# A change to a kernel

A Trainium2 kernel in raw Bass. Each change is traced through the code before it is run; then its result is given, and at the end why.

## The inputs

From the reference program:

~~~python
kernel_name = 'mk_recurrent_d1_jaxref_r4_e8a0e9'
~~~

The reference program's inputs, by name, type and shape:

~~~text
L0_attn_x: float32 [16, 512, 256]
L0_attn_w_in: float32 [768, 256]
L0_attn_b_in: float32 [768]
L0_attn_w_out: float32 [256, 256]
L0_attn_b_out: float32 [256]
L0_ffn_gate_w: float32 [8, 256]
L0_ffn_w_gate: float32 [8, 128, 256]
L0_ffn_w_up: float32 [8, 128, 256]
L0_ffn_w_down: float32 [8, 256, 128]
~~~

## The kernel

This version passes the check below. Parts that the changes do not touch are left out, as marked.

~~~python
from contextlib import ExitStack
import concourse.bass as bass
from concourse import mybir
ALU = mybir.AluOpType
ACT = mybir.ActivationFunctionType
F32 = mybir.dt.float32
F32R = mybir.dt.float32r
BF16 = mybir.dt.bfloat16
I32 = mybir.dt.int32
U32 = mybir.dt.uint32
AX_X = mybir.AxisListType.X
P = 128
NEG = -1e30
EPS = 1e-5
PRODUCTS = ((0, 0), (0, 1), (1, 0))
def build(nc, x, w_qkv_t, b_in, w_out_t, b_out, gate_t, w_gate_t, w_up_t, w_down_t, out):
    SEQS, T, D = x.shape
    E, _, I = w_gate_t.shape
    HEADS = 16
    HD = D // HEADS
    N = SEQS * T
    TILES = N // P
    QT = T // P
    DC = D // P
    UNIT_HEADS = HEADS // 2
    PAIRS = UNIT_HEADS // 2
    SCALE = 1.0 / HD ** 0.5
    FT = TILES + E
    FG = FT // 4
    ROWS = FT * P
    DUMP = ROWS
    assert (T, D, I, HD, QT, FT % 4) == (512, 256, 128, 16, 4, 0)
    x_g = x.rearrange("s (t p) d -> s p t d", p=P)
    out_g = out.rearrange("s (t p) d -> s p t d", p=P)
    xn_dram = nc.dram_tensor("xn_scratch", [SEQS, P, QT, D], F32).ap()
    sorted_dram = nc.dram_tensor("sorted_scratch", [ROWS + 2 * E * P, D], F32).ap()
    y_dram = nc.dram_tensor("expert_out_scratch", [ROWS, D], F32).ap()
    parts_dram = nc.dram_tensor("parts_scratch", [2, 4, P, T], F32).ap()
    max_dram = nc.dram_tensor("max_scratch", [2, UNIT_HEADS, T], F32).ap()
    with ExitStack() as ctx:
# ... lines 41 to 50 stand in the diff
        b_v = sb("b_v", [P, D])
        b_o = sb("b_o", [P, D])
        stage = sb("stage", [P, E * 3 * D])
        stage_qkv = stage[:, 0:DC * 3 * D].rearrange("p (c n) -> p c n", c=DC)
        stage_o = stage[:, DC * 3 * D:DC * 4 * D].rearrange("p (c n) -> p c n", c=DC)
        stage_gate = stage[:, DC * 4 * D:DC * (4 * D + E)].rearrange("p (c e) -> p c e", c=DC)
        w_qkv = sb("w_qkv", [P, 2, DC, 3 * D], F32R)
        w_o = sb("w_o", [P, 2, DC, D], F32R)
        w_gl = sb("w_gl", [P, 2, DC, E], F32R)
# ... lines 60 to 75 left out
        x_in = sb("x_in", [P, 2, QT, D])
# ... lines 77 to 80 left out
        xn = sb("xn", [P, 2, QT, D])
# ... lines 82 to 84 left out
        xt = [sb(f"xt{b}", [P, 2, DC, T], F32R) for b in range(2)]
        parts = sb("parts", [P, 4, T])
        stack = [sb(f"stack{c}", [P, 2, PAIRS, T], F32R) for c in range(2)]
        v_stage = scores_and_values[:].rearrange("p a n -> p (a n)").rearrange("p (t h d) -> p t h d", t=QT, d=HD)
        x_next = sb("x_next", [P, QT, D])
        v_aug = [sb(f"v_aug{c}", [P, QT, UNIT_HEADS, 32]) for c in range(2)]
        neg_max = sb("neg_max", [P, 2, QT, 4])
        max_parts = sb("max_parts", [P, QT, 4, 2])
        max_t = sb("max_t", [8, T])
        probs = stage[:, 0:16 * 3 * P].rearrange("p (r h q) -> p r h q", r=4, h=4)
        raw = sb("raw", [P, 4, T])
        recip = sb("recip", [P, HEADS])
        ctx_n = sb("ctx_n", [P, QT, HEADS, HD])
# ... lines 98 to 115 stand in the diff
            residual_ready y_gathered out_ready out_stored waits_passed""".split()
        sem = {name: ctx.enter_context(nc.semaphore(name)) for name in names}
        def carried(eng):
            eng.sem_inc(sem["waits_passed"], 1)
        def later(i, n):
            return not isinstance(i, int) or i >= n
        def product(dst, lhs, rhs, chunks, mm):
            todo = [(c, a, b) for c in range(chunks) for a, b in PRODUCTS]
            for n, (c, a, b) in enumerate(todo):
                last = mm(dst, lhs(a, c), rhs(b, c), start=(n == 0), stop=(n == len(todo) - 1))
            return last
# ... lines 127 to 154 left out
        def key_span(tile):
            lo, hi = max(0, tile - 1), min(QT - 1, tile + 1)
# ... lines 157 to 159 left out
        def _(sp):
# ... lines 161 to 169 left out
            def load_rows(i, b, first=False):
                if not first:
                    sp.wait_ge(sem["xn_done"], i - 1)
                    carried(sp)
                sp.dma_start(x_in[:, b], x_g[i]).then_inc(sem[f"x_loaded{b}"], 16)
            def store_rows(i, b):
                sp.wait_ge(sem["xn_done"], i + 1)
                carried(sp)
                sp.dma_start(xn_dram[i], xn[:, b]).then_inc(sem[f"xn_stored{b}"], 16)
# ... lines 179 to 194 left out
            sp.wait_ge(sem["xn_stored0"], 8 * SEQS)
            sp.wait_ge(sem["xn_stored1"], 8 * SEQS)
            sp.wait_ge(sem["rows_turned"], SEQS)
            sp.dma_start(xn[:, 0], xn_dram[0]).then_inc(sem["xn_again0"], 16)
            sp.dma_start(xn[:, 1], xn_dram[1]).then_inc(sem["xn_again1"], 16)
            with sp.Fori(1, SEQS // 2) as pair:
                for b in range(2):
                    sp.wait_ge(sem["scaled"], 2 * pair + b - 1)
                    carried(sp)
                    sp.dma_start(xn[:, b], xn_dram[2 * pair + b]).then_inc(sem[f"xn_again{b}"], 16)
            sp.wait_ge(sem["scattered0"], 8 * TILES)
            sp.wait_ge(sem["scattered1"], 8 * TILES)
# ... lines 207 to 228 stand in the diff
                sp.dma_start(max_dram[g], max_t[:]).then_inc(sem["max_written"], 16)
                sp.wait_ge(sem["max_written"], 16 * (2 * u + g + 1))
                carried(sp)
                src = max_dram[g].rearrange("(p j l) t -> j l p t", j=2, l=2)
                for j in range(2):
                    r = 64 * j + 3 * HD
                    sp.dma_start(stack[c][r:r + 2, 0, 2 * g:2 * g + 2, :].bitcast(F32),
                                 src[j]).then_inc(sem[f"m_ready{g}"], 16)
            def load_stack(u, g, c):
                src = parts_dram[c].rearrange("b (j d p) t -> j d b (p t)", j=2, d=HD)
                for j in range(2):
                    for t, blocks in enumerate((slice(1, 3), slice(0, 3, 2), slice(1, 4, 2))):
                        r = 64 * j + HD * t
                        dst = stack[c][r:r + HD, :, 2 * g:2 * g + 2, :].rearrange("d b p t -> d b (p t)").bitcast(F32)
                        sp.dma_start(dst, src[j][:, blocks, 2 * g * T:2 * (g + 1) * T]).then_inc(
                            sem[f"stack_ready{g}"], 16)
            sp.dma_start(x_next[:], xn_dram[0]).then_inc(sem["next_loaded"], 16)
            def step(i, c, has):
                u = has.u
                if has.load_next:
                    sp.wait_ge(sem["next_turned"], 2 * (i + 2))
                    carried(sp)
                    sp.dma_start(x_next[:], xn_dram[i + 2]).then_inc(sem["next_loaded"], 16)
                if has.maxima_end:
                    store_maxima(u, 1, c)
                if has.project:
                    sp.wait_ge(sem["parts_lo"], 2 * (u + 2) + 2)
                    carried(sp)
                    sp.dma_start(parts_dram[c].rearrange("b r t -> r b t"), parts[:]).then_inc(sem["parts_written"], 16)
# ... lines 258 to 278 left out
                if c == 1 and has.output:
                    sp.wait_ge(sem["out_ready"], 4 * i)
                    carried(sp)
                    sp.dma_start(out_g[i - 1], gated).then_inc(sem["out_stored"], 16)
                if c == 1 and has.probs:
                    sp.dma_start(xn[:, 0], xn_dram[i]).then_inc(sem["residual_loaded"], 16)
                    sp.dma_start(x_in[:, 0], x_g[i]).then_inc(sem["residual_loaded"], 16)
            attention(sp, step)
            sp.wait_ge(sem["out_stored"], 16 * SEQS)
        @block.gpsimd
        def _(pool):
# ... lines 290 to 296 stand in the diff
            g.affine_select(out=ident[:], in_=ident[:], compare_op=ALU.not_equal, fill=1.0, base=0,
# ... lines 298 to 306 stand in the diff
            g.iota(iota_f[:], pattern=[[1, FT]], base=0, channel_multiplier=0, allow_small_or_imprecise_dtypes=True)
            g.iota(small[:, 0], pattern=[[0, E]], base=0, channel_multiplier=1, allow_small_or_imprecise_dtypes=True)
# ... lines 309 to 322 stand in the diff
                    carried(pool)
                g.tensor_copy(pos4[:, b], position[:, bass.ds(i * 4, 4)]).then_inc(sem["pos_copied"], 1)
                pool.wait_ge(sem["pos_copied"], i + 1)
                carried(pool)
                pool.wait_ge(sem["scaled"], i + 1)
                carried(pool)
                for t in range(4):
                    g.indirect_dma_start(out=sorted_dram[:, :], out_offset=rows_at(pos4[:, b, t:t + 1]),
                                         in_=x_in[:, b, t, :], in_offset=None).then_inc(sem[f"scattered{b}"], 16)
            scatter(0, 0, first=True)
            scatter(1, 1, first=True)
            with pool.Fori(1, SEQS // 2) as pair:
# ... lines 335 to 341 stand in the diff
                    if has.probs:
                        item = n % 4
                        lo, span = key_span(item)
                        pool.wait_ge(sem["ex_done"], 32 * u + 4 * n + 4)
                        carried(pool)
                        if item > 0:
                            v = probs[:, item, :, 0:P]
                            last = g.affine_select(out=v, in_=v, compare_op=ALU.is_ge, fill=0.0, base=0,
# ... lines 350 to 355 left out
                    if n == 1 and has.maxima:
# ... lines 357 to 359 left out
                        if later(u if isinstance(i, int) else i, 1):
                            pool.wait_ge(sem["pv_done"], 8 * u)
# ... lines 362 to 365 left out
                    if c == 0 and n in (2, 3, 4, 5) and has.output:
# ... lines 367 to 369 left out
                        g.tensor_tensor(xn[:, 0, n - 2], xn[:, 0, n - 2], b_o[:], ALU.add).then_inc(
                            sem["residual_ready"], 1)
                    kind, t = OUTPUT_JOBS[c].get(n - 1, none) if n else ((OUTPUT_JOBS[0][7]) if c else none)
                    if kind == "out" and has.output:
                        pool.wait_ge(sem["gated_done"], 4 * (i - 1) + t + 1)
                        carried(pool)
                        g.tensor_tensor(gated[:, t], gated[:, t], x_in[:, 0, t], ALU.add).then_inc(sem["out_ready"], 1)
                    if c == 1 and n >= 6 and has.probs:
                        if n == 6:
# ... lines 379 to 382 left out
                            pool.wait_ge(sem["pos_copied"], SEQS + i + 1)
# ... lines 384 to 387 left out
                        for t in (0, 1) if n == 6 else (2, 3):
                            g.indirect_dma_start(out=y_in[:, t, :], out_offset=None, in_=y_dram[:, :],
                                                 in_offset=rows_at(pos4[:, 0, t:t + 1])).then_inc(sem["y_gathered"], 16)
            attention(pool, step)
        @block.scalar
        def _(act):
            a = nc.scalar
            def deviation(i, b):
                act.wait_ge(sem["stats_done"], i + 1)
                a.activation(sd[:, b, :], mv[:, b, :, 1], ACT.Sqrt, bias=eps_t[:]).then_inc(sem["sd_done"], 1)
            def rows_hi(i, b, first=False):
                act.wait_ge(sem["rows_turned"], i + 1)
# ... lines 400 to 419 stand in the diff
                return ps[:, b:b + 2, :].rearrange("p b (t n) -> p (b t) n", t=2)
            def experts_hi(k, first=False):
                act.wait_ge(sem["experts_turned"], k + 1)
                if not first:
                    act.wait_ge(sem["gu_done"], k)
                a.activation(xt[1][:, 0], ps[:, 0:2, :], ACT.Copy).then_inc(sem["experts_hi"], 1)
            def gate_tanh(k, first=False):
                act.wait_ge(sem["gu_done"], k + 1)
                if not first:
                    act.wait_ge(sem["hid_done"], k)
                a.activation(tanh_g, two_banks(2)[:, :, 0:I], ACT.Tanh, scale=0.5).then_inc(sem["tanh_g_done"], 1)
            def hid_hi(k, first=False):
                act.wait_ge(sem["hid_turned"], k + 1)
                if not first:
                    act.wait_ge(sem["y_done"], k)
                a.activation(hid_t[:, 0], ps[:, 4, :], ACT.Copy).then_inc(sem["hid_hi"], 1)
            def result_tanh(k, first=False):
                act.wait_ge(sem["y_done"], k + 1)
                if not first:
                    act.wait_ge(sem["y_ready"], k)
                a.activation(tanh_y, two_banks(5), ACT.Tanh, scale=0.5).then_inc(sem["tanh_y_done"], 1)
# ... lines 441 to 457 stand in the diff
            act.wait_ge(sem["small_loaded"], 96)
            def next_hi(job, ch):
                act.wait_ge(sem["next_turned"], job + 1)
                a.activation(xt[0][:, 0, ch], ps[:, 7, :], ACT.Copy).then_inc(sem["next_hi"], 1)
            next_hi(0, 0)
            next_hi(1, 1)
            def step(i, c, has):
                u = has.u
                def part_hi(n):
                    act.wait_ge(sem["proj_done"], 2 * (u + 2) + n + 1)
# ... lines 468 to 472 left out
                def exp(n, h):
                    lo, span = key_span(n % 4)
                    e = 4 * n + h
                    act.wait_ge(sem["st_done"], 32 * u + e + 1)
                    if h == 0 and (not isinstance(i, int) or 8 * u + n - 3 > 0):
                        act.wait_ge(sem["pv_done"], 8 * u + n - 3)
                    a.activation(probs[:, n % 4, h, 0:span * P], ps[:, 4 + e % 2, 0:span * P], ACT.Exp,
                                 scale=SCALE).then_inc(sem["ex_done"], 1)
                for n in range(8):
# ... lines 482 to 485 left out
                    if has.turn and n in (3, 4):
                        next_hi(2 * (i + 2) + n - 3, n - 3)
                    if has.probs:
# ... lines 489 to 494 stand in the diff
                        a.activation(ctx_t[:, 0], ps[:, 3, 0:DC * P].rearrange("p (c t) -> p c t", c=DC),
                                     ACT.Copy).then_inc(sem["ctx_hi"], 1)
                    if has.probs:
# ... lines 498 to 500 left out
        def _(dve):
            v = nc.vector
            links = [0]
            def link(ins):
                links[0] += 1
# ... lines 506 to 512 stand in the diff
                    v.memset(stack[c][r:r + 32, 1, :, :].bitcast(F32), 1.0)
            link(v.memset(small[:, 3], 0.0))
            def split(dst, src):
                link(v.tensor_copy(dst(0), src))
                return v.tensor_tensor(dst(1), src, dst(0).bitcast(F32), ALU.subtract)
            dve.wait_ge(sem["weights_loaded"], 48)
            split(lambda h: w_gl[:, h], stage_gate).then_inc(sem["weights_split"], 1)
            split(lambda h: w_qkv[:, h], stage_qkv).then_inc(sem["weights_split"], 1)
            split(lambda h: w_o[:, h], stage_o).then_inc(sem["weights_split"], 1)
            def statistics(i, b):
                dve.wait_ge(sem[f"x_loaded{b}"], 8 * (i - b) + 16)
                for t in range(QT):
                    last = v.bn_stats(bn[:, b, t], x_in[:, b, t])
                last.then_inc(sem["bn_done"], 1)
                dve.wait_ge(sem["bn_done"], i + 1)
                if not isinstance(i, int):
                    carried(dve)
                for t in range(QT):
                    last = v.bn_aggr(mv[:, b, t], bn[:, b, t])
                last.then_inc(sem["stats_done"], 1)
            def normalise(i, b, first=False):
                dve.wait_ge(sem["sd_done"], i + 1)
                v.reciprocal(rstd[:, b], sd[:, b]).then_inc(sem["rstd_done"], 1)
                dve.wait_ge(sem["rstd_done"], i + 1)
                if not first:
                    dve.wait_ge(sem[f"xn_stored{b}"], 8 * (i - b))
                    dve.wait_ge(sem["rows_turned"], i - 1)
                for t in range(QT):
                    last = v.tensor_scalar(xn[:, b, t], x_in[:, b, t], mv[:, b, t, 0:1], rstd[:, b, t:t + 1],
                                           ALU.subtract, ALU.mult)
                last.then_inc(sem["xn_done"], 1)
            def rows_lo(i, b):
                dve.wait_ge(sem["rows_hi"], i + 1)
# ... lines 546 to 574 stand in the diff
            dve.wait_ge(sem["routed"], 1)
            link(v.tensor_tensor(route_a, route_a, rev[:].unsqueeze(1).to_broadcast(tb), ALU.mult))
            link(v.reduce_max(cum[:, 0, :], route_a, AX_X))
# ... lines 578 to 581 left out
            link(v.tensor_scalar(weight[:], weight[:], 0.5, 0.5, ALU.mult, ALU.add))
# ... lines 583 to 588 left out
            count, tiles, ends, base = (small[:, n] for n in (4, 5, 6, 7))
# ... lines 590 to 622 left out
            def scale(i, b, first=False):
# ... lines 624 to 627 left out
                v.tensor_tensor(x_in[:, b], xn[:, b], w, ALU.mult).then_inc(sem["scaled"], 1)
# ... lines 629 to 631 left out
            split(lambda h: w_gu[:, h], stage[:, 0:E * DC * 2 * I]).then_inc(sem["weights_split"], 1)
            split(lambda h: w_dn[:, h], stage[:, E * DC * 2 * I:]).then_inc(sem["weights_split"], 1)
# ... lines 634 to 636 left out
            def two_banks(b):
                return ps[:, b:b + 2, :].rearrange("p b (t n) -> p (b t) n", t=2)
            def experts_lo(k):
                dve.wait_ge(sem["experts_hi"], k + 1)
                v.tensor_tensor(xt[1][:, 1], ps[:, 0:2, :], xt[1][:, 0].bitcast(F32), ALU.subtract).then_inc(
                    sem["experts_lo"], 1)
            def hid_lo(k):
                dve.wait_ge(sem["hid_hi"], k + 1)
                v.tensor_tensor(hid_t[:, 1], ps[:, 4, :], hid_t[:, 0].bitcast(F32), ALU.subtract).then_inc(sem["hid_lo"], 1)
            def gate(k, first=False):
                dve.wait_ge(sem["tanh_g_done"], k + 1)
                v.scalar_tensor_tensor(out=act_g, in0=tanh_g, scalar=1.0, in1=two_banks(2)[:, :, 0:I], op0=ALU.add,
                                       op1=ALU.mult).then_inc(sem["act_g_done"], 1)
                dve.wait_ge(sem["act_g_done"], k + 1)
                if not first:
# ... lines 652 to 662 stand in the diff
            experts_lo(1)
# ... lines 664 to 680 stand in the diff
                    sem["next_lo"], 1)
            next_lo(0, 0)
            next_lo(1, 1)
            def step(i, c, has):
                u = has.u
                def part_lo(n):
                    hi, lo = (1, 0) if n == 0 else (2, 3)
                    dve.wait_ge(sem["parts_hi"], 2 * (u + 2) + n + 1)
                    v.scalar_tensor_tensor(out=parts[:, lo].bitcast(F32R), in0=ps[:, 7, :],
                                           scalar=b_qk[:, 2 * n + c:2 * n + c + 1], in1=parts[:, hi], op0=ALU.add,
                                           op1=ALU.subtract).then_inc(sem["parts_lo"], 1)
                def stage_values(n):
# ... lines 693 to 696 left out
                    v.tensor_tensor(v_stage[:, 2 * n:2 * n + 2], ps[:, 7, :].rearrange("p (t h d) -> p t h d", t=2, d=HD),
                                    bias, ALU.add).then_inc(sem["v_staged"], 1)
                def split_maxima(w, g):
                    m = 2 * w + g
                    dve.wait_ge(sem["s_maxed"], 32 * w + 16 * g + 16)
                    if not isinstance(m, int) or m > 0:
                        dve.wait_ge(sem["max_turned"], m)
                    v.tensor_copy(max_parts[:, :, :, 0].bitcast(F32R), neg_max[:, g]).then_inc(sem["max_hi"], 1)
# ... lines 705 to 711 left out
                        dve.wait_ge(sem["max_written"], 16 * m)
                    v.tensor_copy(max_t[:], ps[0:8, 7, :]).then_inc(sem["max_evacuated"], 1)
                def row_max(n):
# ... lines 715 to 722 stand in the diff
                    if has.maxima_end and n == 1:
                        evacuate_maxima(u, 1)
                    if has.project and n == 2:
# ... lines 726 to 728 left out
                    if has.turn and n in (3, 4):
                        next_lo(2 * (i + 2) + n - 3, n - 3)
                    if has.maxima and n == 5:
                        evacuate_maxima(u + 1, 0)
# ... lines 733 to 743 stand in the diff
                        view = ps[:, 3, :].rearrange("p (h d) -> p h d", d=32)
                        dve.wait_ge(sem["raw_turned"], done + 1)
                        v.reciprocal(recip[:], view[:, :, HD]).then_inc(sem["recip_done"], 1)
                        dve.wait_ge(sem["recip_done"], done + 1)
                        if t == 0 and later(i, 2):
                            dve.wait_ge(sem["ctx_turned"], done)
                        v.tensor_tensor(ctx_n[:, t], view[:, :, 0:HD],
# ... lines 751 to 756 left out
                    if kind == "out" and has.output:
                        dve.wait_ge(sem["o_done"], done + 1)
                        dve.wait_ge(sem["residual_ready"], done + 1)
                        v.tensor_tensor(s_sum[:], ps[:, 3, 0:D], xn[:, 0, t], ALU.add).then_inc(sem["sum_done"], 1)
# ... lines 761 to 774 left out
            attention(dve, step)
        @block.tensor
# ... lines 777 to 783 stand in the diff
                    pe.wait_ge(sem["rows_lo"], i - 1)
                for c in range(DC):
                    for t in range(QT):
                        last = tr(ps[:, 2 * b + c, t * P:(t + 1) * P], xn[:, b, t, c * P:(c + 1) * P], ident[:])
                last.then_inc(sem["rows_turned"], 1)
# ... lines 789 to 835 stand in the diff
                last.then_inc(sem["gu_done"], 1)
            def back_turn(k, first=False):
                pe.wait_ge(sem["hid_done"], k + 1)
                if not first:
                    pe.wait_ge(sem["hid_lo"], k)
                for t in range(4):
# ... lines 842 to 870 stand in the diff
            def turn_next(job, ch):
                if ch == 0:
                    pe.wait_ge(sem["next_loaded"], 8 * (job + 2))
                for t in range(QT):
                    last = tr(ps[:, 7, t * P:(t + 1) * P], x_next[:, t, ch * P:(ch + 1) * P], ident[:])
                last.then_inc(sem["next_turned"], 1)
            turn_next(0, 0)
            pe.wait_ge(sem["next_lo"], 1)
            turn_next(1, 1)
            pe.wait_ge(sem["y_ready"], FG)
            def step(i, c, has):
                u = has.u
                def project(n):
                    off = n * D + c * P
                    product(ps[:, 7, :], lambda a, ch: w_qkv[:, a, ch, off:off + P],
                            lambda a, ch: xt[0][:, a, ch, :], DC, mm).then_inc(sem["proj_done"], 1)
# ... lines 887 to 897 left out
                def spare_job(n):
                    if has.project and n == 0:
                        if has.maxima_end:
                            pe.wait_ge(sem["max_evacuated"], 2 * u + 1)
                        if c == 0:
                            pe.wait_ge(sem["next_lo"], 2 * (i + 2))
# ... lines 904 to 928 left out
                        pe.wait_ge(sem["next_lo"], 2 * (i + 2) + 1)
# ... lines 930 to 934 left out
                            pe.wait_ge(sem["next_lo"], 2 * (i + 3))
# ... lines 936 to 940 left out
                def output_job(n):
# ... lines 942 to 947 left out
                            pe.wait_ge(sem["raw_done"], 4 * i)
# ... lines 949 to 954 left out
                        last.then_inc(sem["raw_turned"], 1)
# ... lines 956 to 964 left out
                    else:
                        pe.wait_ge(sem["ctx_lo"], done + 1)
                        product(ps[:, 3, 0:D], lambda a, ch: ctx_t[:, a, ch, :], lambda a, ch: w_o[:, a, ch, :], DC,
                                mm).then_inc(sem["o_done"], 1)
                def scores_t(n, h):
                    g, item = n // 4, n % 4
                    lo, span = key_span(item)
                    pair, j = 2 * g + h // 2, h % 2
# ... lines 973 to 978 left out
                    mm(ps[:, 4 + e % 2, 0:span * P], stack[c][r, 1, pair, item * P:(item + 1) * P],
                       stack[c][r, 0, pair, lo * P:(lo + span) * P], start=True, stop=True).then_inc(sem["st_done"], 1)
                def scores(n):
                    head, tile = n // 4, n % 4
                    pair, j = head // 2, head % 2
                    lo, span = key_span(tile)
                    if n % 16 == 0:
                        pe.wait_ge(sem[f"stack_ready{head // 4}"], 96 * (u + 2))
                    if not isinstance(i, int) or 32 * (u + 1) + n >= 3:
                        pe.wait_ge(sem["s_maxed"], 32 * (u + 1) + (n - 2 if n >= 2 else n - 1))
# ... lines 989 to 1004 stand in the diff
                    pe.wait_ge(sem["masked"], 8 * w + n + 1)
                    if item == 0:
                        if not isinstance(i, int) or 2 * w + g > 0:
                            pe.wait_ge(sem["raw_done"], 2 * w + g)
                        if g == 0:
                            pe.wait_ge(sem["v_copied"], w + 1)
                    for h in range(4):
                        last = mm(ps[32 * h:32 * h + 32, 6, lo * P:(lo + span) * P], v_aug[half][:, item, 4 * g + h, :],
                                  probs[:, item, h, 0:span * P], start=(item == 0), stop=(item == QT - 1),
                                  tile_position=(0, 32 * h), skip_group_check=True)
                    last.then_inc(sem["pv_done"], 1)
# ... lines 1016 to 1061 left out
    shape = list(arrays["x"].shape)
# ... lines 1063 to 1066 left out
~~~

## The check

Each version is built for the chip and then run in the instruction-level simulator with its race detector on. The run must end, and the outputs must be finite and agree with the reference within bounds. A version can fail by a data race, a semaphore race, a deadlock, NaN or inf, wrong values, a read of memory that it has not written, or a refusal by the build. The simulator fills memory that was never written with NaN and refuses most reads of bytes that still belong to an earlier tile.

## Change 1, to the kernel above

~~~diff
--- before.py
+++ after.py
@@ -41,10 +41,9 @@
         def sb(name, shape, dt=F32):
             return ctx.enter_context(nc.sbuf_tensor(name, shape, dt))
         ident = sb("ident", [P, P])
-        ident_b = sb("ident_b", [P, P], BF16)
         upper_b = sb("upper_b", [P, P], BF16)
         ones_b = sb("ones_b", [P, P], BF16)
-        mask_b = sb("mask_b", [P, 2, P], BF16)
+        mask = sb("mask", [P, 3, P])
         ones64 = sb("ones64", [P, TILES])
         eps_t = sb("eps_t", [P, 1])
         b_qk = sb("b_qk", [P, 4])
@@ -98,18 +97,20 @@
         s_sum = sb("s_sum", [P, D])
         gated = x_in[:, 1]
         y_in = xn[:, 1]
-        xs = ctx_n[:].rearrange("p t h d -> p t (h d)")
+        logits_t = parts
+        zero_rows = ctx_n[:, 0].rearrange("p h d -> p (h d)")
+        xs = [xn[:, b] for b in range(2)]
+        y_out = [x_in[:, b] for b in range(2)]
         tanh_g, act_g, hid = (parts[:, n].rearrange("p (t i) -> p t i", t=4) for n in range(3))
         hid_t = sb("hid_t", [P, 2, 4 * P], F32R)
         ctx_t = hid_t[:, :, 0:DC * P].rearrange("p a (c t) -> p a c t", c=DC)
         tanh_y = raw[:, 0:2].rearrange("p a n -> p (a n)").rearrange("p (t d) -> p t d", t=4)
-        y_out = raw[:, 2:4].rearrange("p a n -> p (a n)").rearrange("p (t d) -> p t d", t=4)
         ps = ctx.enter_context(nc.psum_tensor("ps", [P, 8, T], F32))
         names = """small_loaded weights_loaded weights_split consts_pool x_loaded0 x_loaded1 bn_done stats_done sd_done
-            rstd_done xn_done xn_stored0 xn_stored1 rows_turned rows_hi rows_lo logits_done logits_kept routed route_link
+            rstd_done xn_done xn_stored0 xn_stored1 rows_turned rows_hi rows_lo logits_done logits_copied logits_turned logits_kept routed route_link
             tanh_done onehot_ready counts_done positions_ready xn_again0 xn_again1 scaled padded pos_copied scattered0
-            scattered1 experts_in experts_turned experts_hi experts_lo gu_done tanh_g_done act_g_done hid_done hid_turned
-            hid_hi hid_lo y_done tanh_y_done y_ready y_stored next_loaded next_turned next_hi next_lo proj_done
+            scattered1 experts_in0 experts_in1 experts_turned experts_hi experts_lo gu_done tanh_g_done act_g_done hid_done hid_turned
+            hid_hi hid_lo y_done tanh_y_done y_ready y_stored0 y_stored1 next_loaded next_turned next_hi next_lo proj_done
             parts_hi parts_lo parts_written v_done v_staged v_copied stack_ready0 stack_ready1 s_done s_maxed max_hi
             max_lo max_turned max_evacuated max_written m_ready0 m_ready1 st_done ex_done masked pv_done raw_done
             raw_turned recip_done ctx_done ctx_turned ctx_hi ctx_lo o_done sum_done gated_done residual_loaded
@@ -207,22 +208,26 @@
             sp.wait_ge(sem["padded"], 16 * 2 * E)
             xs_dram = sorted_dram[0:ROWS].rearrange("(k t p) d -> k p t d", p=P, t=4)
             ys_dram = y_dram.rearrange("(k t p) d -> k p t d", p=P, t=4)
-            def experts_load(k, first=False):
-                if not first:
-                    sp.wait_ge(sem["experts_turned"], k)
+            def experts_load(k, b, first=False):
+                if not first:
+                    sp.wait_ge(sem["experts_turned"], k - 1)
                     carried(sp)
-                sp.dma_start(xs, xs_dram[k]).then_inc(sem["experts_in"], 16)
-            def experts_store(k):
+                sp.dma_start(xs[b], xs_dram[k]).then_inc(sem[f"experts_in{b}"], 16)
+            def experts_store(k, b):
                 sp.wait_ge(sem["y_ready"], k + 1)
                 carried(sp)
-                sp.dma_start(ys_dram[k], y_out).then_inc(sem["y_stored"], 16)
-            experts_load(0, first=True)
-            experts_load(1)
-            with sp.Fori(2, FG) as k:
-                experts_load(k)
-                experts_store(k - 2)
-            experts_store(FG - 2)
-            experts_store(FG - 1)
+                sp.dma_start(ys_dram[k], y_out[b]).then_inc(sem[f"y_stored{b}"], 16)
+            experts_load(0, 0, first=True)
+            experts_load(1, 1, first=True)
+            with sp.Fori(1, FG // 2) as pair:
+                experts_load(2 * pair, 0)
+                experts_store(2 * pair - 2, 0)
+                experts_load(2 * pair + 1, 1)
+                experts_store(2 * pair - 1, 1)
+            experts_store(FG - 2, 0)
+            experts_store(FG - 1, 1)
+            sp.wait_ge(sem["y_stored0"], 8 * FG)
+            sp.wait_ge(sem["y_stored1"], 8 * FG)
             def store_maxima(u, g, c):
                 sp.wait_ge(sem["max_evacuated"], 2 * u + g + 1)
                 carried(sp)
@@ -290,7 +295,7 @@
             g = nc.gpsimd
             g.memset(ident[:], 0.0)
             g.memset(upper_b[:], 1.0)
-            g.memset(mask_b[:], 0.0)
+            g.memset(mask[:], 0.0)
             g.memset(ones_b[:], 1.0)
             g.memset(eps_t[:], EPS).then_inc(sem["consts_pool"], 1)
             pool.wait_ge(sem["consts_pool"], 1)
@@ -298,9 +303,9 @@
                             pattern=[[-1, P]], channel_multiplier=1)
             g.affine_select(out=upper_b[:], in_=upper_b[:], compare_op=ALU.is_gt, fill=0.0, base=0,
                             pattern=[[1, P]], channel_multiplier=-1)
-            g.affine_select(out=mask_b[:, 0], in_=mask_b[:, 0], compare_op=ALU.is_ge, fill=NEG, base=0,
+            g.affine_select(out=mask[:, 0], in_=mask[:, 0], compare_op=ALU.is_ge, fill=NEG, base=0,
                             pattern=[[1, P]], channel_multiplier=-1)
-            g.affine_select(out=mask_b[:, 1], in_=mask_b[:, 1], compare_op=ALU.is_ge, fill=NEG, base=0,
+            g.affine_select(out=mask[:, 2], in_=mask[:, 2], compare_op=ALU.is_ge, fill=NEG, base=0,
                             pattern=[[-1, P]], channel_multiplier=1)
             g.iota(rev[:], pattern=[[-1, E]], base=E, channel_multiplier=0, allow_small_or_imprecise_dtypes=True)
             g.iota(iota_t[:], pattern=[[P, TILES]], base=0, channel_multiplier=0, allow_small_or_imprecise_dtypes=True)
@@ -309,14 +314,12 @@
             g.iota(small[:, 1], pattern=[[P, E]], base=DUMP, channel_multiplier=1, allow_small_or_imprecise_dtypes=True)
             g.iota(small[:, 2], pattern=[[P, E]], base=0, channel_multiplier=1,
                    allow_small_or_imprecise_dtypes=True).then_inc(sem["consts_pool"], 1)
-            pool.wait_ge(sem["consts_pool"], 2)
-            g.tensor_copy(ident_b[:], ident[:]).then_inc(sem["consts_pool"], 1)
             def rows_at(ap):
                 return bass.IndirectOffsetOnAxis(ap=ap, axis=0)
             pool.wait_ge(sem["positions_ready"], 1)
             for n in range(2 * E):
                 g.indirect_dma_start(out=sorted_dram[:, :], out_offset=rows_at(pad_position[:, n:n + 1]),
-                                     in_=xs[:, 0, :], in_offset=None).then_inc(sem["padded"], 16)
+                                     in_=zero_rows, in_offset=None).then_inc(sem["padded"], 16)
             def scatter(i, b, first=False):
                 if not first:
                     pool.wait_ge(sem[f"scattered{b}"], 32 * (i - b))
@@ -335,7 +338,8 @@
                 scatter(2 * pair, 0)
                 scatter(2 * pair + 1, 1)
             pool.wait_ge(sem["small_loaded"], 96)
-            pool.wait_ge(sem["y_stored"], 16 * FG)
+            pool.wait_ge(sem["y_stored0"], 8 * FG)
+            pool.wait_ge(sem["y_stored1"], 8 * FG)
             def step(i, c, has):
                 u = has.u
                 for n in range(8):
@@ -400,20 +404,31 @@
                 if not first:
                     act.wait_ge(sem["logits_done"], i - 1)
                 a.activation(xt[b][:, 0], ps[:, 2 * b:2 * b + 2, :], ACT.Copy).then_inc(sem["rows_hi"], 1)
+            def copy_logits(i, b, first=False):
+                act.wait_ge(sem["logits_done"], i + 1)
+                if not first:
+                    act.wait_ge(sem["logits_turned"], i - 1)
+                a.activation(logits_t[0:E, b], ps[0:E, 4 + b, :], ACT.Copy).then_inc(sem["logits_copied"], 1)
             act.wait_ge(sem["consts_pool"], 1)
             deviation(0, 0)
             deviation(1, 1)
             rows_hi(0, 0, first=True)
             deviation(2, 0)
+            copy_logits(0, 0, first=True)
             rows_hi(1, 1, first=True)
-            with act.Fori(1, SEQS // 2 - 1) as pair:
+            deviation(3, 1)
+            copy_logits(1, 1, first=True)
+            rows_hi(2, 0)
+            with act.Fori(2, SEQS // 2) as pair:
+                deviation(2 * pair, 0)
+                copy_logits(2 * pair - 2, 0)
+                rows_hi(2 * pair - 1, 1)
                 deviation(2 * pair + 1, 1)
+                copy_logits(2 * pair - 1, 1)
                 rows_hi(2 * pair, 0)
-                deviation(2 * pair + 2, 0)
-                rows_hi(2 * pair + 1, 1)
-            deviation(SEQS - 1, 1)
-            rows_hi(SEQS - 2, 0)
+            copy_logits(SEQS - 2, 0)
             rows_hi(SEQS - 1, 1)
+            copy_logits(SEQS - 1, 1)
             act.wait_ge(sem["routed"], 1)
             a.activation(weight[:], top[:], ACT.Tanh, scale=0.5).then_inc(sem["tanh_done"], 1)
             def two_banks(b):
@@ -441,17 +456,17 @@
             experts_hi(0, first=True)
             gate_tanh(0, first=True)
             experts_hi(1)
+            gate_tanh(1)
             hid_hi(0, first=True)
-            gate_tanh(1)
             experts_hi(2)
             result_tanh(0, first=True)
-            hid_hi(1)
             with act.Fori(2, FG - 1) as k:
                 gate_tanh(k)
+                hid_hi(k - 1)
                 experts_hi(k + 1)
                 result_tanh(k - 1)
-                hid_hi(k)
             gate_tanh(FG - 1)
+            hid_hi(FG - 2)
             result_tanh(FG - 2)
             hid_hi(FG - 1)
             result_tanh(FG - 1)
@@ -489,6 +504,12 @@
                         exp(n, 0)
                         exp(n, 1)
                         exp(n, 2)
+                    if n == 0 and has.probs_end or n == 4 and has.probs:
+                        act.wait_ge(sem["pv_done"], 8 * u + n)
+                        if n == 4 and c == 0 and later(i, 1):
+                            act.wait_ge(sem["raw_turned"], 4 * i)
+                        a.activation(raw[:, (2 * c + n // 4 - 1) % 4], ps[:, 6, :], ACT.Copy).then_inc(
+                            sem["raw_done"], 1)
                     kind, t = OUTPUT_JOBS[c].get(n, none)
                     if kind == "back" and has.output:
                         act.wait_ge(sem["ctx_turned"], 4 * (i - 1) + t + 1)
@@ -506,7 +527,7 @@
                 ins.then_inc(sem["route_link"], 1)
                 dve.wait_ge(sem["route_link"], links[0])
             v.memset(ones64[:], 1.0)
-            v.memset(xs[:, 0, :], 0.0)
+            v.memset(zero_rows, 0.0)
             for c in range(2):
                 v.memset(v_aug[c][:], 1.0)
                 for r in (32, 96):
@@ -546,29 +567,37 @@
                 v.tensor_tensor(xt[b][:, 1], ps[:, 2 * b:2 * b + 2, :], xt[b][:, 0].bitcast(F32),
                                 ALU.subtract).then_inc(sem["rows_lo"], 1)
             def keep_logits(i, b):
-                dve.wait_ge(sem["logits_done"], i + 1)
+                dve.wait_ge(sem["logits_turned"], i + 1)
                 v.tensor_copy(logits[:, bass.ds(i * QT, QT), :],
-                              ps[:, 4 + b, 0:QT * E].rearrange("p (t e) -> p t e", t=QT)).then_inc(sem["logits_kept"], 1)
+                              ps[:, 6 + b, 0:QT * E].rearrange("p (t e) -> p t e", t=QT)).then_inc(sem["logits_kept"], 1)
             statistics(0, 0)
             normalise(0, 0, first=True)
             statistics(1, 1)
             normalise(1, 1, first=True)
+            statistics(2, 0)
             rows_lo(0, 0)
-            with dve.Fori(1, SEQS // 2) as pair:
+            normalise(2, 0)
+            statistics(3, 1)
+            rows_lo(1, 1)
+            normalise(3, 1)
+            keep_logits(0, 0)
+            with dve.Fori(2, SEQS // 2) as pair:
                 statistics(2 * pair, 0)
+                rows_lo(2 * pair - 2, 0)
+                normalise(2 * pair, 0)
+                keep_logits(2 * pair - 3, 1)
+                statistics(2 * pair + 1, 1)
+                rows_lo(2 * pair - 1, 1)
+                normalise(2 * pair + 1, 1)
                 keep_logits(2 * pair - 2, 0)
-                normalise(2 * pair, 0)
-                rows_lo(2 * pair - 1, 1)
-                statistics(2 * pair + 1, 1)
-                keep_logits(2 * pair - 1, 1)
-                normalise(2 * pair + 1, 1)
-                rows_lo(2 * pair, 0)
+            rows_lo(SEQS - 2, 0)
+            keep_logits(SEQS - 3, 1)
             rows_lo(SEQS - 1, 1)
             keep_logits(SEQS - 2, 0)
             keep_logits(SEQS - 1, 1)
             dve.wait_ge(sem["logits_kept"], SEQS)
             tb = [P, TILES, E]
-            dve.wait_ge(sem["consts_pool"], 3)
+            dve.wait_ge(sem["consts_pool"], 2)
             link(v.reduce_max(top[:], logits, AX_X))
             v.tensor_tensor(route_a, logits, top[:].unsqueeze(2).to_broadcast(tb),
                             ALU.is_equal).then_inc(sem["routed"], 1)
@@ -652,11 +681,11 @@
                     dve.wait_ge(sem["hid_turned"], k)
                 v.scalar_tensor_tensor(out=hid, in0=act_g, scalar=0.5, in1=two_banks(2)[:, :, I:2 * I], op0=ALU.mult,
                                        op1=ALU.mult).then_inc(sem["hid_done"], 1)
-            def result(k, first=False):
+            def result(k, b, first=False):
                 dve.wait_ge(sem["tanh_y_done"], k + 1)
                 if not first:
-                    dve.wait_ge(sem["y_stored"], 16 * k)
-                v.scalar_tensor_tensor(out=y_out, in0=tanh_y, scalar=1.0, in1=two_banks(5), op0=ALU.add,
+                    dve.wait_ge(sem[f"y_stored{b}"], 8 * (k - b))
+                v.scalar_tensor_tensor(out=y_out[b], in0=tanh_y, scalar=1.0, in1=two_banks(5), op0=ALU.add,
                                        op1=ALU.mult).then_inc(sem["y_ready"], 1)
             experts_lo(0)
             gate(0, first=True)
@@ -664,17 +693,23 @@
             hid_lo(0)
             gate(1)
             experts_lo(2)
-            result(0, first=True)
+            result(0, 0, first=True)
             hid_lo(1)
-            with dve.Fori(2, FG - 1) as k:
-                gate(k)
-                experts_lo(k + 1)
-                result(k - 1)
-                hid_lo(k)
+            gate(2)
+            experts_lo(3)
+            result(1, 1, first=True)
+            with dve.Fori(1, FG // 2 - 1) as pair:
+                for b in range(2):
+                    k = 2 * pair + b
+                    hid_lo(k)
+                    gate(k + 1)
+                    experts_lo(k + 2)
+                    result(k, b)
+            hid_lo(FG - 2)
             gate(FG - 1)
-            result(FG - 2)
+            result(FG - 2, 0)
             hid_lo(FG - 1)
-            result(FG - 1)
+            result(FG - 1, 1)
             def next_lo(job, ch):
                 dve.wait_ge(sem["next_hi"], job + 1)
                 v.tensor_tensor(xt[0][:, 1, ch], ps[:, 7, :], xt[0][:, 0, ch].bitcast(F32), ALU.subtract).then_inc(
@@ -715,8 +750,13 @@
                     head, tile = n // 4, n % 4
                     lo, span = key_span(tile)
                     dve.wait_ge(sem["s_done"], 32 * (u + 1) + n + 1)
-                    v.tensor_reduce(neg_max[:, head // 4, tile, head % 4:head % 4 + 1], ps[:, n % 3, 0:span * P], AX_X,
-                                    ALU.max, negate=True).then_inc(sem["s_maxed"], 1)
+                    carried(dve)
+                    first = 1 if tile == 0 else 0
+                    v.tensor_tensor_reduce(out=ps[:, n % 3, 0:span * P], in0=ps[:, n % 3, 0:span * P],
+                                           in1=mask[:, first:first + span].rearrange("p b k -> p (b k)"),
+                                           scale=-1.0, scalar=-NEG, op0=ALU.add, op1=ALU.min,
+                                           accum_out=neg_max[:, head // 4, tile, head % 4:head % 4 + 1]).then_inc(
+                        sem["s_maxed"], 1)
                 for n in range(8):
                     if has.project and n == 0:
                         part_lo(0)
@@ -733,11 +773,6 @@
                     if has.maxima:
                         row_max(4 * n)
                         row_max(4 * n + 1)
-                    if n == 0 and has.probs_end or n == 4 and has.probs:
-                        dve.wait_ge(sem["pv_done"], 8 * u + n)
-                        if n == 4 and c == 0 and later(i, 1):
-                            dve.wait_ge(sem["raw_turned"], 4 * i)
-                        v.tensor_copy(raw[:, (2 * c + n // 4 - 1) % 4], ps[:, 6, :]).then_inc(sem["raw_done"], 1)
                     kind, t = OUTPUT_JOBS[c].get(n, none)
                     done = 4 * (i - 1) + t if kind and has.output else 0
                     if kind == "turn" and has.output:
@@ -777,7 +812,7 @@
         def _(pe):
             mm = nc.tensor.matmul
             tr = nc.tensor.transpose
-            pe.wait_ge(sem["consts_pool"], 3)
+            pe.wait_ge(sem["consts_pool"], 2)
             def turn(i, b, first=False):
                 pe.wait_ge(sem["xn_done"], i + 1)
                 if not first:
@@ -789,47 +824,62 @@
             def gate_logits(i, b, first=False):
                 pe.wait_ge(sem["rows_lo"], i + 1)
                 if not first:
+                    pe.wait_ge(sem["logits_copied"], i - 1)
+                product(ps[0:E, 4 + b, :], lambda a, c: w_gl[:, a, c, :], lambda a, c: xt[b][:, a, c, :], DC, mm).then_inc(
+                    sem["logits_done"], 1)
+            def logits_back(i, b, first=False):
+                pe.wait_ge(sem["logits_copied"], i + 1)
+                carried(pe)
+                if not first:
                     pe.wait_ge(sem["logits_kept"], i - 1)
+                    carried(pe)
                 for t in range(QT):
-                    last = product(ps[:, 4 + b, t * E:(t + 1) * E], lambda a, c: xt[b][:, a, c, t * P:(t + 1) * P],
-                                   lambda a, c: w_gl[:, a, c, :], DC, mm)
-                last.then_inc(sem["logits_done"], 1)
+                    last = tr(ps[:, 6 + b, t * E:(t + 1) * E], logits_t[0:E, b, t * P:(t + 1) * P], ident[0:E, 0:E])
+                last.then_inc(sem["logits_turned"], 1)
             turn(0, 0, first=True)
             turn(1, 1, first=True)
             pe.wait_ge(sem["weights_split"], 1)
             gate_logits(0, 0, first=True)
             turn(2, 0)
+            logits_back(0, 0, first=True)
             gate_logits(1, 1, first=True)
-            with pe.Fori(1, SEQS // 2 - 1) as pair:
+            turn(3, 1)
+            logits_back(1, 1, first=True)
+            gate_logits(2, 0)
+            with pe.Fori(2, SEQS // 2) as pair:
+                turn(2 * pair, 0)
+                logits_back(2 * pair - 2, 0)
+                gate_logits(2 * pair - 1, 1)
                 turn(2 * pair + 1, 1)
+                logits_back(2 * pair - 1, 1)
                 gate_logits(2 * pair, 0)
-                turn(2 * pair + 2, 0)
-                gate_logits(2 * pair + 1, 1)
-            turn(SEQS - 1, 1)
-            gate_logits(SEQS - 2, 0)
+            logits_back(SEQS - 2, 0)
             gate_logits(SEQS - 1, 1)
+            logits_back(SEQS - 1, 1)
             pe.wait_ge(sem["onehot_ready"], 1)
             oh = one_hot_b[:].rearrange("p t e -> p (t e)")
             mm(ps[:, 0, :], upper_b[:], oh, start=True, stop=True)
             mm(ps[:, 1, :], ones_b[:], oh, start=True, stop=True).then_inc(sem["counts_done"], 1)
             pe.wait_ge(sem["positions_ready"], 1)
             pe.wait_ge(sem["weights_split"], 5)
-            def front_turn(k, first=False):
-                pe.wait_ge(sem["experts_in"], 16 * (k + 1))
+            def front_turn(k, b, first=False):
+                pe.wait_ge(sem[f"experts_in{b}"], 8 * (k - b) + 16)
                 if not first:
                     pe.wait_ge(sem["experts_lo"], k)
                 for c in range(DC):
                     for t in range(4):
-                        last = tr(ps[:, c, t * P:(t + 1) * P], xs[:, t, c * P:(c + 1) * P], ident[:])
+                        last = tr(ps[:, c, t * P:(t + 1) * P], xs[b][:, t, c * P:(c + 1) * P], ident[:])
                 last.then_inc(sem["experts_turned"], 1)
             def expert_at(k, t):
                 return pe.value_load(expert_of[0:1, bass.ds(k * 4 + t, 1)], min_val=0, max_val=E - 1)
             def front_products(k, first=False):
+                e = expert_at(k, 0)
                 pe.wait_ge(sem["experts_lo"], k + 1)
                 if not first:
                     pe.wait_ge(sem["hid_done"], k)
                 for t in range(4):
-                    e = expert_at(k, t)
+                    if t > 0:
+                        e = expert_at(k, t)
                     last = product(ps[:, 2 + t // 2, (t % 2) * 2 * I:(t % 2 + 1) * 2 * I],
                                    lambda a, c: xt[1][:, a, c, t * P:(t + 1) * P],
                                    lambda a, c: w_gu[:, a, bass.ds(e * (DC * 2 * I) + c * 2 * I, 2 * I)], DC, mm)
@@ -842,29 +892,37 @@
                     last = tr(ps[:, 4, t * P:(t + 1) * P], hid[:, t, :], ident[:])
                 last.then_inc(sem["hid_turned"], 1)
             def back_products(k, first=False):
+                e = expert_at(k, 0)
                 pe.wait_ge(sem["hid_lo"], k + 1)
                 if not first:
                     pe.wait_ge(sem["y_ready"], k)
                 for t in range(4):
-                    e = expert_at(k, t)
+                    if t > 0:
+                        e = expert_at(k, t)
                     last = product(ps[:, 5 + t // 2, (t % 2) * D:(t % 2 + 1) * D],
                                    lambda a, c: hid_t[:, a, t * P:(t + 1) * P],
                                    lambda a, c: w_dn[:, a, bass.ds(e * D, D)], 1, mm)
                 last.then_inc(sem["y_done"], 1)
-            front_turn(0, first=True)
+            front_turn(0, 0, first=True)
             front_products(0, first=True)
-            front_turn(1)
+            front_turn(1, 1)
+            front_products(1)
             back_turn(0, first=True)
-            front_products(1)
-            front_turn(2)
+            front_turn(2, 0)
             back_products(0, first=True)
-            back_turn(1)
-            with pe.Fori(2, FG - 1) as k:
-                front_products(k)
-                front_turn(k + 1)
-                back_products(k - 1)
-                back_turn(k)
+            with pe.Fori(1, FG // 2 - 1) as pair:
+                for b in range(2):
+                    k = 2 * pair + b
+                    front_products(k)
+                    back_turn(k - 1)
+                    front_turn(k + 1, 1 - b)
+                    back_products(k - 1)
+            front_products(FG - 2)
+            back_turn(FG - 3)
+            front_turn(FG - 1, 1)
+            back_products(FG - 3)
             front_products(FG - 1)
+            back_turn(FG - 2)
             back_products(FG - 2)
             back_turn(FG - 1)
             back_products(FG - 1)
@@ -989,16 +1047,8 @@
                     r = slice(64 * j, 64 * j + 3 * HD)
                     dst = ps[:, n % 3, 0:span * P]
                     mm(dst, stack[1 - c][r, 0, pair, tile * P:(tile + 1) * P],
-                       stack[1 - c][r, 1, pair, lo * P:(lo + span) * P], start=True, stop=False, skip_group_check=True)
-                    if span == 3:
-                        edge = dst.rearrange("p (b k) -> p b k", k=P)[:, 0:3:2, :]
-                        last = mm(edge, ident_b[:], mask_b[:], start=False, stop=True, skip_group_check=True)
-                    elif tile == 0:
-                        last = mm(dst[:, P:2 * P], ident_b[:], mask_b[:, 1], start=False, stop=True,
-                                  skip_group_check=True)
-                    else:
-                        last = mm(dst[:, 0:P], ident_b[:], mask_b[:, 0], start=False, stop=True, skip_group_check=True)
-                    last.then_inc(sem["s_done"], 1)
+                       stack[1 - c][r, 1, pair, lo * P:(lo + span) * P], start=True, stop=True).then_inc(
+                        sem["s_done"], 1)
                 def context(w, half, n):
                     g, item = n // 4, n % 4
                     lo, span = key_span(item)
~~~

### Trace

1. The hunks, with SEQS=16, E=8, FG=18 (from `ones64` sized by TILES and a 512-column one-hot).
- `ident_b` and `mask_b` go; fp32 `mask` [P,3,P] comes (+768 B per partition; left-out buffers prevent a total).
- Aliases: `logits_t`=`parts`, `zero_rows`=`ctx_n[:,0]`, `xs[b]`=`xn[:,b]`, `y_out[b]`=`x_in[:,b]`.
- New semaphores: `logits_copied`, `logits_turned`, `experts_in0/1`, `y_stored0/1`.
- SP: expert loads and stores double-buffered.
- Pool: mask blocks 0 and 2, `consts_pool` ends at 2, padding from `zero_rows`, two `y_stored` waits.
- ACT: `copy_logits` (bank 4+b), expert order changed, `raw` copy from bank 6 taken over.
- DVE: `keep_logits` from bank 6+b, new orders, `result(k,b)`, `tensor_tensor_reduce` on banks 0-2, `raw` copy removed.
- PE: logits into `ps[0:E,4+b]`, `logits_back`, `front_turn(k,b)`, `expert_at` hoisted, mask matmuls removed.

2. Constants. Is `mask` written before use? `memset(mask)` precedes `pool.wait_ge(consts_pool,1)`, and the selects follow it. The last iota raises the count to 2, which DVE and PE now await. The removed block took the third increment with it, and no printed wait for 3 remains.

3. Does the logits phase deadlock?
- PE: turn0, turn1, gl0, turn2, back0, gl1, turn3, back1, gl2, turn4, back2.
- gl0 needs `rows_lo` 1. DVE issues it after stat2, and ACT's rows_hi(0) comes before deviation(2).
- turn2 needs norm2, which needs deviation(2), issued before copy0.
- gl1 needs rows_lo(1), after stat3; rows_hi(1) follows copy0, which needs only gl0.
- gl2 needs rows_lo(2), after keep0 (back0 done) and stat4.
- back2 needs copy2 (`logits_done` 3, `logits_turned` 1) and `logits_kept` 1.
- Middle, pair 4: back6 needs `logits_kept` 5 from keep4, issued at the end of pair 3.
- Tail: back14 needs kept 13 (keep12, last trip). back15 needs kept 14 (keep13) and copy15, after gl15.
No cycle appears. SP's load and store order is left out; statistics and normalise keep their relative order.

4. Are the logits buffers reused safely?
- Bank 4+b is rewritten after `logits_copied` i-1, so copy i-2 is done.
- `logits_t[0:E,b]` is rewritten after `logits_turned` i-1.
- Bank 6+b is rewritten after `logits_kept` i-1.
- `xt[b]` is rewritten after `logits_done` i-1.
Shapes: stationary [128,8], moving [128,512], output [8,512], one bank. Each transpose reads [8,128] that the copy wrote and gives [128,8]; four fill the 32 columns `keep_logits` reads. The Trainium skill, PSUM — Partial Sum Buffer, allows several non-accumulating transposes in one bank. Whether float32r takes an 8-column stationary, the Trainium skill does not say. `parts` is next written by `gate_tanh(0)`, downstream of `logits_kept` 16.

5. Can `xs[b]` or `y_out[b]` overwrite live data? SP loads only after `scattered0/1` reach 512. Each scatter waited on `scaled`, so the reads of `xn` and `x_in` have ended. result(0,0) and result(1,1) descend from those loads through `experts_in`. load(2) waits `experts_turned` 1 (turn 0 read `xn[:,0]`); load(17) waits 16 (turn 15). `front_turn(3,1)` waits 8·2+16=32, the second load of slot 1. result(2,0) waits `y_stored0` 16; result(17,1) waits 128, eight stores. One DMA is in flight per semaphore, and each slot totals 9·16=144=8·FG.

6. Does the expert phase deadlock?
- fp1 needs `experts_lo` 2 and `hid_done` 1; both precede hid_lo(0) on DVE.
- ACT's gate_tanh(1) passes, then hid_hi(0) after bt0.
- gate(1) needs `hid_turned` 1 from bt0. ft2, experts_hi(2), experts_lo(2), bp0 and result(0) follow.
- k=2: fp2 needs `experts_lo` 3 and `hid_done` 2, both issued. gate_tanh(2), bt1, hid_hi(1) (`y_done` 1), hid_lo(1), gate(2), ft3, experts_lo(3), bp1 (`y_ready` 1), result(1).
- SP: store(2) precedes load(5). It needs result(2), hence bp2, which PE issues after ft4 and before ft5.
- Tail: PE fp16, bt15, ft17, bp15, fp17, bt16, bp16, bt17, bp17. ACT's loop ends at k=16 with experts_hi(17); DVE's ends at k=15 with gate(16), experts_lo(17), result(15). Every counter reaches 18.
Bank 4 is rewritten after `hid_lo` k, banks 2-3 after `hid_done` k, banks 5-6 after `y_ready` k. The hoisted `expert_at` still follows `positions_ready`.

7. Hand-over to attention. SP waits both `y_stored` at 144 before reloading `x_in[:,0]` and `xn[:,0]`. Pool waits for both before gathering from `y_dram` into `xn[:,1]`. DVE's write of `gated` is left out. `zero_rows` is set by DVE ahead of `positions_ready`, and SP's `padded` wait of 256 ends the padding reads long before `ctx_n` is rewritten.

8. Does `row_max` still give the negated masked maximum? Tile 0 spans own and next block and takes `mask[:,1:3]` (zero, upper edge). Tile 3 takes `mask[:,0:2]`; tiles 1-2 take all three. This matches the removed edge matmuls. Read as out = −(s+mask) with a min from 1e30, the accumulator is −max; masked entries become about +1e30, finite. One tensor input is in PSUM and the PSUM write is 4-byte, both within the PSUM rules. The Trainium skill does not name this instruction or say where `scale` applies, so that reading is from the arguments. The new write into bank n%3 is ordered before PE's next use: scores(n≥2) waits `s_maxed` n-2, covering row_max(n-3); n=0 waits 32(u+1)−1, covering item 30 in bank 0.

9. The `raw` copy on ACT. Its two waits moved with it, and `context` still waits `raw_done` before restarting bank 6. Slots run 3, 0, 1, 2; the `raw_turned` 4i wait at slot 0 comes before the later slots in ACT's FIFO. The last `tanh_y` read is covered by PE's `y_ready` FG wait. Is there a cycle? At n=4 ACT awaits context(3) after exp(4,2) and before exp(4,3). context(3) needs `masked`, hence exp(3,3), already issued. A cycle would arise if PE placed context(3) behind work that depends on exp(4,3); PE's slot order is left out.

10. Weighing. The printed lines show no unordered access, miscounted wait, unwritten read or cycle. What stays open is the builder's acceptance of `tensor_tensor_reduce` and of the 8-column float32r product, then the unseen PE order. The riskiest new access is the in-place PSUM write in `row_max`, closed by PE's `s_maxed` wait in `scores`. The version is expected to pass.

Verdict before the run: it passes the check (chance of passing: 62 in 100).

### Result

The version passed the check.

## Why change 1 passed

A near version failed with a data race:

~~~text
RaceCondition: Single-core race (core 0)
WRITE(masked_scores) without proper synchronization with prior op WRITE(masked_scores) which is DVE instruction #421, but this WRITE is only synchronized with DVE instructions through #419.
Prior Instruction I-3107 : DVE TENSOR_TENSOR_REDUCE_ADD_MIN out=[dt.float32@masked_scores_set:[[384, 128], [1, 256]], dt.float32@neg_max_set:[[32, 128], [1, 1]]] in=[dt.float32@ps_set:[[4096, 128], [1, 256]], dt.float32@mask_set+128:[[384, 128], [1, 256]], 1000000000000000000000000000000, -1] isa_opcode=174 verify=True op_name=TENSOR_TENSOR_REDUCE_ADD_MIN rd1_en=True subdim=0 shape=CustomDveShape.TTSS imm2=0.0 row=1 perf_max=0 stateful=False 
[cut]
~~~

From that version to this one:

~~~diff
--- before.py
+++ after.py
@@ -45,5 +45,4 @@
         ones_b = sb("ones_b", [P, P], BF16)
         mask = sb("mask", [P, 3, P])
-        masked_scores = sb("masked_scores", [P, 3 * P])
         ones64 = sb("ones64", [P, TILES])
         eps_t = sb("eps_t", [P, 1])
@@ -754,5 +753,5 @@
                     carried(dve)
                     first = 1 if tile == 0 else 0
-                    v.tensor_tensor_reduce(out=masked_scores[:, 0:span * P], in0=ps[:, n % 3, 0:span * P],
+                    v.tensor_tensor_reduce(out=ps[:, n % 3, 0:span * P], in0=ps[:, n % 3, 0:span * P],
                                            in1=mask[:, first:first + span].rearrange("p b k -> p (b k)"),
                                            scale=-1.0, scalar=-NEG, op0=ALU.add, op1=ALU.min,
~~~

The exposed place is the elementwise output of `tensor_tensor_reduce` in `row_max`, written 32 times a unit by DVE. The deciding rule comes from the message: two DVE instructions that write the same bytes need a semaphore chain or an explicit drain between them, even on one engine. The Trainium skill, VectorE: DVE Perf Modes, measures a same-engine read-after-write and is silent on write-after-write, so harm on a chip is not shown.

The near version sent every result to one buffer, `out=masked_scores[:, 0:span * P]`. The prior instruction I-3107 has 256 columns, `mask_set+128` and no offset on `ps_set` or `neg_max_set`: tile 0, n=0. The second write is likely `row_max(1)`. Its wait on `s_done` reaches `scores(1)`, which never waits for `row_max(0)` of its own unit. That fits a write synchronized through #419 but not #421.

The passing version has `out=ps[:, n % 3, 0:span * P]`, so neighbouring calls write different banks. A bank's next DVE write comes through PE: `pe.wait_ge(sem["s_maxed"], 32 * (u + 1) + (n - 2 if n >= 2 else n - 1))`, then `s_done`. For n≥3 this covers `row_max(n-3)`, same bank. n=0 waits 32(u+1)−1, item 30, bank 0. n=1 waits 32(u+1), item 31, bank 1. n=2 waits the same value, past item 29 in bank 2.

The trace in hindsight. Step 8 decided it, with step 10 naming the in-place PSUM write and the `s_maxed` wait. Step 8 closed that write against PE's next matmul; the DVE write-after-write that the near version broke, and the case n=1, were not traced, though the same wait closes both. Step 1 inferred SEQS=16, E=8 and FG=18. Step 3 (SP's order), step 7 (`positions_ready`, `gated`) and step 9 (`exp(4,3)`, PE's slot order) rested on left-out lines. The pass settles, for build and simulator only, the acceptance of `tensor_tensor_reduce` and the 8-column float32r product, the reading of `scale=-1.0`, the SBUF fit and the cycle suspected in step 9.

To carry over. When a reduce is replaced by a fused instruction that also writes an elementwise output, check that output for write-after-write between successive calls on the same engine. Find the semaphore chain that orders each reuse of those bytes, including the wrap from one unit to the next.
